# A change to a kernel

A Trainium2 kernel in raw Bass. Each change is traced through the code before it is run; then its result is given, and at the end why.

## The inputs

From the reference program:

~~~python
kernel_name = 'mk_conv_preact_d2_conv_nchw256_r2_f67811'
~~~

The reference program's inputs, by name, type and shape:

~~~text
x: float32 [2, 128, 128, 128]
L0_conv_qkv_w: float32 [384, 128]
L0_conv_qkv_b: float32 [384]
L0_conv_proj_w: float32 [128, 128]
L0_conv_proj_b: float32 [128]
L0_conv_bias_table: float32 [961, 8]
L1_conv_value_proj_w: float32 [128, 128]
L1_conv_value_proj_b: float32 [128]
L1_conv_offset_mask_w: float32 [216, 128]
L1_conv_offset_mask_b: float32 [216]
L1_conv_output_proj_w: float32 [128, 128]
L1_conv_output_proj_b: float32 [128]
~~~

## The kernel

This version passes the check below. Parts that the changes do not touch are left out, as marked.

~~~python
from contextlib import ExitStack
import concourse.bass as bass
from concourse import mybir
ALU = mybir.AluOpType
ACT = mybir.ActivationFunctionType
AX = mybir.AxisListType
F32 = mybir.dt.float32
BF16 = mybir.dt.bfloat16
I32 = mybir.dt.int32
U32 = mybir.dt.uint32
U16 = mybir.dt.uint16
B, C, H, W = 2, 128, 128, 128
PIX = H * W
P = 128
WS = 16
# ... lines 16 to 55 left out
HALVES = COLS // 2
# ... lines 57 to 62 left out
RING_O = 8
EPOCH = 4
EPOCHS = GROUPS // EPOCH
RING_E = 2
KI = COLS * KG
KE = EPOCH * KI
BLOCK = 16
LINES = EPOCH * COLS
# ... lines 71 to 74 left out
V_FIRST, V_LAST = 12, 24
AHEAD_OFF = LEAD + 1
def count(n):
    return max(n, 0) + 1 if isinstance(n, int) else n + 1
class Spot:
    def __init__(self, q, half, epoch, place):
        self.q, self.half, self.epoch, self.place = q, half, epoch, place
    def on(self, d):
        to = self.place + d
        return Spot(self.q + d, self.half + to // 2 - self.place // 2, self.epoch + to // EPOCH - self.place // EPOCH,
                    to % RING_O)
    def epoch_slot(self):
        return self.place // EPOCH
    def has(self, d):
        return not isinstance(self.q, int) or 0 <= self.q + d < GROUPS
def ends_epoch(s, d):
    return (s.place + d) % EPOCH == EPOCH - 1
def first_spot(q):
    return Spot(q, q // 2, q // EPOCH, q % RING_O)
def start_counts(eng, sems):
    for s in sems:
        eng.sem_inc(s, 1)
def group_matrix(nc, pool, ctx, mat, ready):
# ... lines 98 to 143 left out
class Fixed:
    def __init__(self, nc, ctx):
        def sb(name, shape, dt=F32):
            return ctx.enter_context(nc.sbuf_tensor(name, shape, dt))
# ... lines 148 to 226 left out
def attention(nc, x, w_qkv, b_qkv, bv_row, rel_rev, attended, rel_rows, parts_dram, info_out, far_sums, vals, fixed, late_weights,
              b_om):
    with ExitStack() as ctx:
        def sb(name, shape, dt=F32):
            return ctx.enter_context(nc.sbuf_tensor(name, shape, dt))
        counted = []
        def sem(name):
            counted.append(ctx.enter_context(nc.semaphore(name)))
            return counted[-1]
        wqkv_sb = sb("wqkv_sb", [P, 3 * C])
        bqkv_sb = sb("bqkv_sb", [P, 3])
        bqn_sb = sb("bqn_sb", [P, 1])
        bv_sb = sb("bv_sb", [P, C])
# ... lines 240 to 264 left out
        on = sb("on", [P, 4, 2, C])
# ... lines 266 to 270 left out
        s_ps = ctx.enter_context(nc.psum_tensor("s_ps", [P, 2, 2, NT], F32))
        pt_ps = ctx.enter_context(nc.psum_tensor("pt_ps", [P, 3, 2, NT], F32))
        o_ps = ctx.enter_context(nc.psum_tensor("o_ps", [P, 2 * NT], F32))
        x_ps = ctx.enter_context(nc.psum_tensor("x_ps", [P, 2 * NH * VA], F32))
        qkv_ps = ctx.enter_context(nc.psum_tensor("qkv_ps", [P, 512], F32))
        x_view = x_ps[:].rearrange("p (a h c) -> p a h c", a=2, h=NH)
        weights_in = sem("weights_in")
# ... lines 278 to 308 left out
        v_read = sem("v_read")
        split_step = sem("split_step")
        parts_out = sem("parts_out")
        stack_in = sem("stack_in")
        s_done = sem("s_done")
        max_done = sem("max_done")
        exp_done = sem("exp_done")
        t_done = sem("t_done")
        t_read_v = sem("t_read_v")
        t_read_a = sem("t_read_a")
        pv_done = sem("pv_done")
        recip_done = sem("recip_done")
        o_read = sem("o_read")
        x_done = sem("x_done")
        norm_done = sem("norm_done")
        y_out = [sem("y_out0"), sem("y_out1")]
        sp_passed = sem("sp_passed")
        pool_passed = sem("pool_passed")
        dve_passed = sem("dve_passed")
        block = ctx.enter_context(nc.Block())
        T_BANK = (0, 1, 2, 1)
        NSTAT = PIX // 2048
        x_chan = x.rearrange("b c h w -> b c (h w)")
        def token_rows(dram, p, w, half):
            strip = p // 4
            at = strip * (WS * W * C) + half * (NT // 2 // WS * W * C) + ((p % 4) * 2 + w) * (WS * C)
# ... lines 335 to 350 stand in the diff
                sp.dma_start(dst, src).then_inc(rows_out, 16)
            for n in range(2, NSTAT):
                load_stats(n)
            for n in range(6):
                if n >= 2:
                    sp.wait_ge(chunk_in[n % 2], count(16 * (n // 2)))
                sp.dma_start(strips[:, n * CHUNK:(n + 1) * CHUNK],
                             x_chan[0][:, n * CHUNK:(n + 1) * CHUNK]).then_inc(chunk_in[n % 2], 16)
            sp.wait_ge(rows_out, count(16 * WS))
            for yq in range(WS):
                half, row = yq // 8, yq % 8
                src = bass.AP(rel_rows.tensor, rel_rows.offset + (WS - 1 - yq) * WS,
                              [[NH * REL * WS, WS], [REL * WS, NH], [1, NT]])
                sp.dma_start(nbias[row * WS:(row + 1) * WS, :, half, :], src).then_inc(bias_in, 16)
# ... lines 365 to 374 left out
            def restack(p, par):
# ... lines 376 to 378 left out
                for t, (tq, tk) in enumerate(TERMS):
                    for qk_i, part in ((0, tq), (1, tk)):
                        row = 3 * 2 * 2 * NT
                        src = bass.AP(parts_dram.tensor,
                                      parts_dram.offset + par * P * row + (part * 2 + qk_i) * 2 * NT,
                                      [[row, HD], [HD * row, NH], [1, 2 * NT]])
                        sp.dma_start(stack[t * HD:(t + 1) * HD, par, qk_i], src).then_inc(stack_in, 16)
# ... lines 386 to 427 left out
            for t, src in (*late_weights, (bom[:], b_om.partition_broadcast(P))):
                sp.dma_start(t, src).then_inc(w_in, 16)
            for col in (*range(PAD), *range(PAD + W, XP)):
                sp.dma_start(at(vals, col * YP * C, [[NOTHING, YP * C // NOTHING], [1, NOTHING]]),
                             nothing[0:YP * C // NOTHING, :]).then_inc(pad_out, 16)
            for row in (0, PAD + H):
                sp.dma_start(at(vals, (PAD * YP + row) * C, [[YP * C, W], [1, PAD * C]]),
                             nothing[:, 0:PAD * C]).then_inc(pad_out, 16)
            pair(PAIRS - 1, 1, left=0)
            store(PAIRS - 1, 0, 1)
            store(PAIRS - 1, 1, 1)
            for par in range(2):
                sp.wait_ge(y_out[par], count(64 * (PAIRS // 2)))
            sp.wait_ge(far_cleared, count(16 * PAIRS))
            sp.wait_ge(pad_out, count(16 * (XP - W + 2)))
        @block.gpsimd
        def _(pool):
            identity_matrix(nc, pool, ident, id_ready)
            group_matrix(nc, pool, ctx, gmat, gmat_ready)
            nc.gpsimd.memset(va[:], 0.0).then_inc(va_ones, 1)
            pool.wait_ge(va_ones, count(1))
            nc.gpsimd.memset(va[:, :, :, :, HD:HD + 1], 1.0).then_inc(va_ones, 1)
            nc.gpsimd.memset(nothing[:], 0.0).then_inc(no_ready, 1)
            sample_info(nc, pool, info[:], info_int, info_step)
            scratch = probT[:].rearrange("p n a k -> p (n a k)")
            fixed_tiles(nc, pool, fixed, scratch, consts)
            def normalise(p, par):
                pool.wait_ge(chunk_in[par], count(16 * (p // 2 + 2)))
                pool.wait_ge(chunk_in[1 - par], count(16 * (p // 2 + 2 + par)))
                src = strips[:, bass.ds(((p // 4) % 2) * (WS * W) + (p % 4) * 2 * WS, (WS - 1) * W + 2 * WS)]
                src = bass.AP(src.tensor, src.offset, [src.ap[0], [W, WS], [WS, 2], [1, WS]])
                dst = xraw[:].rearrange("p (w r c) -> p r w c", w=2, r=WS)
                pool.wait_ge(xn_ready, count(p))
                pool.sem_inc(pool_passed, 1)
                nc.gpsimd.tensor_copy(dst, src).then_inc(win_copied, 1)
# ... lines 463 to 488 left out
            split(0)
            normalise(1, 1)
            split(1)
            with pool.Fori(0, PAIRS // 4 - 1) as i:
                for par in range(2):
                    normalise(2 * i + 2 + par, par)
                    split(2 * i + 2 + par)
            pool.wait_ge(gn_ready, count(4))
            with pool.Fori(0, PAIRS // 4) as i:
                for par in range(2):
                    normalise(2 * i + PAIRS // 2 + par, par)
                    split(2 * i + PAIRS // 2 + par)
            fixed_bias(nc, pool, fixed, bom, bom_parts, w_in, bias_split)
        @block.tensor
        def _(pe):
            pe.wait_ge(weights_in, count(48))
            pe.wait_ge(id_ready, count(2))
            pe.wait_ge(gmat_ready, count(3))
            def group_sums(b):
                pe.wait_ge(gn_step, count(3 * b + 3))
                nc.tensor.matmul(x_ps[:, HD + 2:HD + 4], gmat[:], ex[:], start=True, stop=True).then_inc(gn_sum, 1)
                pe.wait_ge(gn_coef, count(9 * b + 1))
            group_sums(0)
            def proj_q(p, par):
                pe.wait_ge(xn_ready, count(p + 1))
                pe.wait_ge(k_read, count(p))
                pe.wait_ge(v_read, count(p - 1))
                nc.tensor.matmul(qkv_ps[:], wqkv_sb[:, 0:C], xn[:, par, :], start=True, stop=True).then_inc(q_done, 1)
            def proj_k(p, par):
                pe.wait_ge(q_read, count(p + 1))
                nc.tensor.matmul(qkv_ps[:], wqkv_sb[:, C:2 * C], xn[:, par, :], start=True, stop=True) \
                  .then_inc(k_done, 1)
            def proj_v(p, par):
                pe.wait_ge(k_read, count(min(p + 2, PAIRS) if isinstance(p, int) else p + 2))
                for n in range(4):
                    mm = nc.tensor.matmul(qkv_ps[:, n * C:(n + 1) * C], xn[:, par, n * P:(n + 1) * P],
                                          wqkv_sb[:, 2 * C:3 * C], start=True, stop=True)
# ... lines 526 to 601 left out
                pair(2 * i + 1, 1)
                pair(2 * i + 2, 0)
            group_sums(1)
            with pe.Fori(0, (PAIRS - 4 - STAT_PAIRS) // 2) as i:
                pair(2 * i + STAT_PAIRS + 1, 1)
                pair(2 * i + STAT_PAIRS + 2, 0)
            pair(PAIRS - 3, 1)
            pair(PAIRS - 2, 0, left=1)
            pair(PAIRS - 1, 1, left=0)
            for n in range(SLOTS - T_LAG, SLOTS):
                turn(PAIRS - 1, n)
            weigh(PAIRS - 1, 3, 1)
            turn_out(2 * PAIRS - 1, 1)
        @block.scalar
        def _(act):
            def root(b):
                act.wait_ge(gn_ready, count(2 * b + 1))
                nc.scalar.activation(gv[:, 1:2], gv[:, 0:1], ACT.Sqrt).then_inc(gn_root, 1)
            root(0)
            act.wait_ge(weights_in, count(48))
            nc.scalar.mul(bqn_sb[:], bqkv_sb[:, 0:1], -SCALE).then_inc(bq_neg, 1)
            act.wait_ge(bq_neg, count(1))
            def read_q(p):
                act.wait_ge(q_done, count(p + 1))
                act.wait_ge(split_step, count(4 * p))
                nc.scalar.activation(qk[:, 0, :], qkv_ps[:], ACT.Identity, bias=bqn_sb[:, 0:1],
                                     scale=-SCALE).then_inc(q_read, 1)
            def read_k(p):
                act.wait_ge(k_done, count(p + 1))
                nc.scalar.activation(qk[:, 1, :], qkv_ps[:], ACT.Identity, bias=bqkv_sb[:, 1:2]).then_inc(k_read, 1)
# ... lines 632 to 668 left out
            root(1)
            act.wait_ge(gn_root, count(2))
            nc.scalar.activation(spare[:], gv[:, 1:2], ACT.Exp, scale=-1.0)
            with act.Fori(0, (PAIRS - 4 - STAT_PAIRS) // 2) as i:
                pair(2 * i + STAT_PAIRS + 1)
                pair(2 * i + STAT_PAIRS + 2)
            pair(PAIRS - 3)
            pair(PAIRS - 2, left=1)
            pair(PAIRS - 1, left=0)
            for m in range(SLOTS - READ_LAG_A, SLOTS):
                if m % 2 == 0:
                    read_turned(PAIRS - 1, m)
            read_o(2 * PAIRS - 1, 1)
        @block.vector
        def _(dve):
            def scales(b):
                nc.vector.bn_aggr(mv[:], bn[:].rearrange("p a b -> p (a b)")).then_inc(gn_step, 1)
                dve.wait_ge(gn_step, count(3 * b + 1))
                nc.vector.tensor_copy(ex[:, 0:1], mv[:, 0:1]).then_inc(gn_step, 1)
                nc.vector.scalar_tensor_tensor(out=ex[:, 1:2], in0=mv[:, 0:1], scalar=mv[:, 0:1], in1=mv[:, 1:2],
                                               op0=ALU.mult, op1=ALU.add).then_inc(gn_step, 1)
                dve.wait_ge(gn_sum, count(b + 1))
                group_scales(nc, dve, x_ps[:, HD + 2:HD + 4], gst, gv, gn[:, b, 0:1], gn[:, b, 1:2], gn_coef, 9 * b,
                             gn_ready, 2 * b, gn_root, b)
            for n in range(NSTAT):
                dve.wait_ge(st_in[n % 2], count(16 * (n // 2 + 1)))
                for m in range(4):
                    ins = nc.vector.bn_stats(bn[:, 4 * n + m, :], stats_in[:, n % 2, m * 512:(m + 1) * 512])
                ins.then_inc(st_used, 1)
            dve.wait_ge(st_used, count(NSTAT))
# ... lines 699 to 705 left out
            dve.wait_ge(weights_in, count(48))
            def read_v(p, par):
                dve.wait_ge(v_done, count(p + 1))
                dve.wait_ge(pv_done, count(4 * (p - 1)))
                nc.vector.tensor_tensor(va[:, par, :, :, 0:HD],
                                        qkv_ps[:].rearrange("p (n h c) -> p n h c", n=4, h=NH),
                                        bv_sb[:].rearrange("p (h c) -> p h c", h=NH).unsqueeze(1)
# ... lines 713 to 780 left out
def deformable(nc, x, attended, fixed, vals, off_out, key_out, info_out, far_sums, out):
    with ExitStack() as ctx:
        def sb(name, shape, dt=F32):
            return ctx.enter_context(nc.sbuf_tensor(name, shape, dt))
        counted = []
        def sem(name):
            counted.append(ctx.enter_context(nc.semaphore(name)))
            return counted[-1]
# ... lines 789 to 803 left out
        off = sb("off", [P, RING_O, COLS, KG, 3])
# ... lines 805 to 817 left out
        mf = sb("mf", [P, RING_O, COLS, KG])
# ... lines 819 to 846 left out
        om_ps = ctx.enter_context(nc.psum_tensor("om_ps", [P, 2, 512], F32))
        sum_ps = ctx.enter_context(nc.psum_tensor("sum_ps", [P, 2, COLS * H], F32))
        wt_ps = ctx.enter_context(nc.psum_tensor("wt_ps", [P, HALVES, 512], F32))
        out_ps = ctx.enter_context(nc.psum_tensor("out_ps", [P, COLS * H], F32))
        few_ps = ctx.enter_context(nc.psum_tensor("few_ps", [P, 512], F32))
        cnt_ps, a_ps = few_ps[:, 0:8], few_ps[:, 8:16]
        x_in = [sem(f"x_in{n}") for n in range(4)]
        att_in = [sem(f"att_in{n}") for n in range(ATTS)]
        a_done = sem("a_done")
        a_read = sem("a_read")
# ... lines 857 to 889 left out
        ssum_ready = sem("ssum_ready")
        f_in = [sem("f_in0"), sem("f_in1")]
        t_done = sem("dt_done")
        out_done = sem("out_done")
        res_ready = sem("res_ready")
        stored = [sem("stored0"), sem("stored1")]
        sp_passed = sem("d_sp_passed")
        pool_passed = sem("d_pool_passed")
        dve_passed = sem("d_dve_passed")
        act_passed = sem("d_act_passed")
        far_step = ctx.enter_context(nc.semaphore("far_step"))
        gathered = ctx.enter_context(nc.semaphore("gathered"))
        fetched = ctx.enter_context(nc.semaphore("fetched"))
        scattered = ctx.enter_context(nc.semaphore("scattered"))
        off_stored = sem("off_stored")
        block = ctx.enter_context(nc.Block())
        x_chan = x.rearrange("b c h w -> b c (h w)")
        out_chan = out.rearrange("b c h w -> b c (h w)")
        X_IN = 4
        lines = x1[:].rearrange("p (y x) -> p y x", x=W)
        NA = H // COLS
        LOADS = ((W + AHEAD_V + 1) // 2, (W + AHEAD_V) // 2)
        def at(dram, offset, dims):
            return bass.AP(dram.tensor, dram.offset + offset, dims)
        def tap_pieces(par, r):
            to = min(TAPS - 2, RING - (COLS * par + r)) if COLS * par + r != COLS else TAPS - 1
            return (0, to), (to, TAPS)
        def each_group(eng, body):
            for q in range(RING_O):
                body(first_spot(q))
            with eng.Fori(0, GROUPS // RING_O - 2) as i:
                for u in range(RING_O):
                    body(Spot(RING_O * i + RING_O + u, RING_O // 2 * i + (RING_O + u) // 2,
                              RING_O // EPOCH * i + (RING_O + u) // EPOCH, u))
            for q in range(GROUPS - RING_O, GROUPS):
                body(first_spot(q))
        def each_step(eng, body):
            for v in range(V_FIRST):
                body(v, v % VROWS, v // VROWS)
            with eng.Fori(0, (V_LAST - V_FIRST) // VROWS) as i:
                for u in range(VROWS):
                    body(VROWS * i + V_FIRST + u, u, i + V_FIRST // VROWS)
            for v in range(V_LAST, GROUPS):
# ... lines 933 to 940 stand in the diff
                        sp.wait_ge(a_done, count(b * NA + a))
                    sp.dma_start(att[:, a % ATTS], at(attended, (b * NA + a) * (COLS * W * C), [[C, P], [W * C, COLS], [1, C]])) \
# ... lines 943 to 949 stand in the diff
                    sp.wait_ge(res_ready, count(b * GROUPS + s.q + 1))
                    if not isinstance(s.q, int):
                        sp.sem_inc(sp_passed, 1)
                    sp.wait_ge(stored[s.place % 2], count(16 * (b * (GROUPS // 2) + s.half)))
                    if not isinstance(s.q, int):
                        sp.sem_inc(sp_passed, 1)
                    sp.dma_start(at(out, b * (C * PIX) + s.q * (COLS * W), [[PIX, P], [1, COLS * W]]),
                                 x1[:, bass.ds(s.q * (COLS * W), COLS * W)]) \
                      .then_inc(stored[s.place % 2], 16)
                def next_lines(s):
                    sp.wait_ge(stored[s.place % 2], count(16 * (b * (GROUPS // 2) + s.half + 1)))
                    if not isinstance(s.q, int):
                        sp.sem_inc(sp_passed, 1)
                    if isinstance(s.q, int):
                        load_lines(b + 1, s.q)
                    else:
                        n = s.place % X_IN
                        sp.wait_ge(x_in[n], count(16 * ((b + 1) * (NA // X_IN) + s.epoch)))
                        sp.sem_inc(sp_passed, 1)
                        sp.dma_start(x1[:, bass.ds(s.q * (COLS * W), COLS * W)],
# ... lines 970 to 981 stand in the diff
                def load_column(n, slot, earlier):
                    sp.wait_ge(v_in[slot % 2], count(16 * earlier))
                    sp.sem_inc(sp_passed, 1)
                    sp.dma_start(vring[:, slot], at(vals, n * (YP * C), [[C, P], [1, TAPS * C]])) \
                      .then_inc(v_in[slot % 2], 16)
                def store_offsets(s):
                    n = b * GROUPS + s.q
                    sp.wait_ge(off_ready, count(n + 1))
                    sp.sem_inc(sp_passed, 1)
                    sp.wait_ge(far_done, count(b * EPOCHS + s.epoch + 1))
                    sp.sem_inc(sp_passed, 1)
                    sp.wait_ge(off_stored, count(16 * (n + RING_O)))
                    sp.dma_start(at(off_out[s.epoch_slot()], s.place % EPOCH * (COLS * W * KG * 3),
                                    [[KG * 3, P], [W * KG * 3, COLS], [1, KG * 3]]),
                                 off[:, s.place].rearrange("p r k t -> p r (k t)")).then_inc(off_stored, 16)
                def store_found(s):
                    n, par = b * GROUPS + s.q, s.place % 2
                    sp.wait_ge(det_step, count(3 * n + 3))
                    if not isinstance(s.q, int):
                        sp.sem_inc(sp_passed, 1)
                    sp.wait_ge(found_out[par], count(16 * (b * (GROUPS // 2) + s.half)))
                    if not isinstance(s.q, int):
                        sp.sem_inc(sp_passed, 1)
                    sp.dma_start(at(key_out[s.epoch_slot()], s.place % EPOCH * (COLS * W * KG), [[KG, P], [W * KG, COLS], [1, KG]]),
                                 found[:, par]).then_inc(found_out[par], 16)
                def load_keys(s):
                    n = b * EPOCHS + s.epoch
                    for par in range(2):
                        sp.wait_ge(found_out[par], count(16 * (b * (GROUPS // 2) + EPOCH // 2 * (s.epoch + 1))))
                        if not isinstance(s.q, int):
                            sp.sem_inc(sp_passed, 1)
                    sp.wait_ge(far_done, count(n + 1))
                    if not isinstance(s.q, int):
                        sp.sem_inc(sp_passed, 1)
                    sp.wait_ge(keys_in, count(16 * n))
                    if not isinstance(s.q, int):
# ... lines 1018 to 1029 left out
                def store_values(v, slot, turn):
# ... lines 1031 to 1033 left out
                    if isinstance(v, int) and 0 <= v - 2 < LEAD:
                        store_found(first_spot(v - 2))
                    if isinstance(v, int) and v == EPOCH + 2:
                        load_keys(first_spot(EPOCH - 1))
                    if isinstance(v, int) and 0 <= v - EPOCH < LEAD:
                        store_offsets(first_spot(v - EPOCH))
                    if isinstance(v, int) and V_FIRST - ATTS <= v < V_FIRST:
                        n = v - V_FIRST + ATTS
# ... lines 1042 to 1051 left out
                def columns(s):
                    for r in range(COLS):
# ... lines 1054 to 1057 left out
                        if r == 1 and s.has(LEAD):
                            store_offsets(s.on(LEAD))
                        if r == 1 and s.has(-1):
                            load_far(s.on(-1))
                        if r == 2 and s.has(LEAD):
                            store_found(s.on(LEAD))
                        if r == 2 and s.has(-RES_LAG - 1):
                            store_lines(s.on(-RES_LAG - 1))
                        if r == 3 and s.has(LEAD) and ends_epoch(s, LEAD):
                            load_keys(s.on(LEAD))
                        if r == 3 and s.has(-RES_LAG - 2) and b + 1 < B:
                            next_lines(s.on(-RES_LAG - 2))
                each_group(sp, columns)
                load_far(first_spot(GROUPS - 1))
                if b + 1 < B:
                    sp.wait_ge(prod_ready, count(2 * (b + 1) * W))
                    for a in range(ATTS):
                        sp.dma_start(att[:, a], at(attended, ((b + 1) * NA + a) * (COLS * W * C),
                                                   [[C, P], [W * C, COLS], [1, C]])).then_inc(att_in[a], 16)
                for q in range(GROUPS - RES_LAG - 1, GROUPS):
                    store_lines(first_spot(q))
                if b + 1 < B:
                    for q in range(GROUPS - RES_LAG - 2, GROUPS):
                        next_lines(first_spot(q))
            for par in range(2):
                sp.wait_ge(stored[par], count(16 * B * (GROUPS // 2)))
        @block.gpsimd
        def _(pool):
            pool.sem_inc(far_done, RING_E)
            with pool.Fori(0, B) as b:
                with pool.Fori(0, NA // X_IN) as i:
                    for n in range(X_IN):
                        pool.wait_ge(x_in[n], count(16 * (b * (NA // X_IN) + i + 1)))
                        pool.sem_inc(pool_passed, 1)
                        rows = lines[:, bass.ds((X_IN * i + n) * COLS, COLS), :]
                        nc.gpsimd.tensor_tensor(rows, rows, bproj_sb[:].unsqueeze(1).to_broadcast([P, COLS, W]),
                                                ALU.add).then_inc(b_added, 1)
                pool.wait_ge(g_sq, count(2 * b + 2))
                pool.sem_inc(pool_passed, 1)
                def normalise(v):
                    if v >= XVS:
                        pool.wait_ge(v_done, count(b * GROUPS + v - XVS + 2))
                        pool.sem_inc(pool_passed, 1)
                        if v - XVS < AHEAD_OFF:
# ... lines 1102 to 1122 left out
                def gather(dst, src, index, signal, offset=0):
                    pool.indirect_dma_start(out=dst, out_offset=None, in_=src,
# ... lines 1125 to 1168 left out
                def far_rest(e, slot):
                    with pool.Fori(0, EPOCH) as u:
# ... lines 1171 to 1187 left out
                with pool.Fori(0, EPOCHS // RING_E) as i:
                    for slot in range(RING_E):
# ... lines 1190 to 1193 left out
                        with pool.If(n_rounds > 0):
                            pool.wait_ge(off_stored, count(16 * (b * GROUPS + EPOCH * (e + 1) + RING_O)))
# ... lines 1196 to 1202 left out
                            with pool.Fori(0, n_rounds) as t:
                                restart()
                                def look_ahead():
                                    then(nc.gpsimd.tensor_copy(pos[:].unsqueeze(2), far_at[:, slot, :, bass.ds(t + 1, 1)]))
                                    look_up()
                                far_round(far[:, slot, bass.ds(t, 1)], look_ahead)
                            pool.wait_ge(fetched, 32)
                            clear(fetched)
                            with pool.If(n_rounds > 7):
                                far_rest(e, slot)
                            pool.wait_ge(scattered, 16)
                            clear(scattered)
                        pool.sem_inc(far_done, 1)
        @block.tensor
        def _(pe):
            pe.sem_inc(a_done, ATTS - 1)
            pe.sem_inc(v_done, 1)
            pe.sem_inc(sum_done, 2 * 2)
            pe.sem_inc(t_done, RING_F)
            with pe.Fori(0, B) as b:
                with pe.Fori(0, NA // ATTS) as i:
                    for place in range(ATTS):
                        a = b * NA + ATTS * i + place
                        pe.wait_ge(att_in[place], count(16 * (b * (NA // ATTS) + i + 1)))
                        pe.wait_ge(a_read, count(a))
                        for r in range(COLS):
                            mm = nc.tensor.matmul(sum_ps[:, place % 2, r * W:(r + 1) * W], att[:, place, r, :], wproj_sb[:],
                                                  start=True, stop=True)
                        mm.then_inc(a_done, 1)
                pe.wait_ge(g_step, count(3 * b + 3))
                nc.tensor.matmul(a_ps[:, 0:2], gmat[:], ex[:], start=True, stop=True).then_inc(g_sum, 1)
                def offsets(q, src):
                    n = b * GROUPS + q
                    if not isinstance(q, int) or q >= AHEAD_OFF:
                        pe.wait_ge(xn_ready, count(b * (GROUPS - AHEAD_OFF) + q - AHEAD_OFF + 1))
                    pe.wait_ge(off_ready, count(n))
                    for half in range(HALVES):
                        nc.tensor.matmul(om_ps[:, half, 0:2 * OM].rearrange("p (r o) -> p r o", r=2), bom_ones[:],
                                         bom_rows[:].unsqueeze(1).to_broadcast([P, 2, OM]), start=True, stop=False)
                        for r in range(2):
                            mm = nc.tensor.matmul(om_ps[:, half, r * OM:(r + 1) * OM], src[:, 2 * half + r, :],
                                                  wom_sb[:], start=False, stop=(r == 1))
                    mm.then_inc(om_done, 1)
                def weights(q, half):
                    n = b * GROUPS + q
                    pe.wait_ge(tt_ready, count(n + 1))
                    if not isinstance(q, int) or q > 0:
                        pe.wait_ge(prod_ready, count(2 * (b * W + COLS * q + 2 * half + 2 - COLS)))
                    nc.tensor.matmul(wt_ps[:, half, 0:2 * TAP_W], bom_ones[:], no_col[:].to_broadcast([P, 2 * TAP_W]),
                                     start=True, stop=False)
                    acc = wt_ps[:, half, 0:2 * TAP_W].rearrange("p (r a k) -> p r a k", r=2, a=TAPS)
                    for jx in range(3):
                        for jy in range(3):
                            mm = nc.tensor.matmul(acc[:, :, jx:jx + KS, jy * G:(jy + KS) * G], ident[:],
                                                  tt[:, jx, jy, 2 * half:2 * half + 2].rearrange(
                                                      "p r (a k) -> p r a k", a=KS),
                                                  start=False, stop=(jx + jy == 4))
                    mm.then_inc(wt_ready, 1)
# ... lines 1261 to 1277 left out
                        mm.then_inc(sum_done, 1)
                def turn(s):
                    par = s.place % 2
                    pe.wait_ge(f_in[par], count(16 * (b * (GROUPS // 2) + s.half + 1)))
                    for r in range(COLS):
                        mm = nc.tensor.matmul(sum_ps[:, par, r * H:(r + 1) * H], fsum[:, s.place % RING_F, r, :], ident[:],
                                              start=False, stop=(r == COLS - 1), is_transpose=True)
                    mm.then_inc(t_done, 1)
                def project(s):
                    n = b * GROUPS + s.q
                    pe.wait_ge(ssum_ready, count(n + 2))
                    pe.wait_ge(res_ready, count(n))
                    nc.tensor.matmul(out_ps[:], wout_sb[:], ssum[:, s.place % RING_S], start=True, stop=True) \
# ... lines 1291 to 1297 stand in the diff
                    taps(s.q, par, 1)
                    if s.has(LEAD - 1) and ends_epoch(s, LEAD - 1):
                        count_far(s.on(LEAD - 1).epoch)
                    if s.has(1):
                        weights(s.on(1).q, 0)
                    taps(s.q, par, 2)
                    if s.has(-LAG):
                        turn(s.on(-LAG))
                    if s.has(LEAD + 1):
                        offsets(s.on(LEAD + 1).q, xn[:, (s.place + LEAD + 1) % 2])
                    taps(s.q, par, 3)
                def value(v, slot, turn):
                    par = slot % 2
                    if isinstance(v, int) and v >= V_LAST:
                        pe.wait_ge(vn_late, count(b * (GROUPS - V_LAST) + v - V_LAST + 1))
                    else:
                        pe.wait_ge(vn_ready[par], count(b * (V_LAST // 2) + turn * (VROWS // 2) + slot // 2 + 1))
                    pe.wait_ge(vrow_ready, count(b * GROUPS + v))
                    for r in range(COLS):
                        mm = nc.tensor.matmul(sum_ps[:, par, r * C:(r + 1) * C], xv[:, slot, r, :], wvalue_sb[:],
                                              start=True, stop=True)
                    mm.then_inc(v_done, 1)
                    if isinstance(v, int):
                        if v < AHEAD_OFF:
                            offsets(v, xv[:, slot])
# ... lines 1323 to 1329 stand in the diff
                for q in range(GROUPS - 2 * LAG, GROUPS):
                    project(first_spot(q))
        @block.scalar
        def _(act):
            act.sem_inc(ssum_ready, 1)
            with act.Fori(0, B) as b:
                act.wait_ge(g_sq, count(2 * b + 1))
                nc.scalar.activation(gv[:, 1:2], gv[:, 0:1], ACT.Sqrt).then_inc(g_root, 1)
                act.wait_ge(g_sq, count(2 * b + 2))
                def normalise(q, par, older):
                    act.wait_ge(om_done, count(older))
                    src = lines[:, q * COLS:(q + 1) * COLS, :] if isinstance(q, int) else \
                        lines[:, bass.ds(q * COLS, COLS), :]
                    nc.scalar.activation(xn[:, par], src, ACT.Identity, bias=gn[:, 1:2],
                                         scale=gn[:, 0:1]).then_inc(xn_ready, 1)
                def xy(t):
                    return t.rearrange("p r (t k) -> p r t k", t=2)
                def xy_off(s):
                    return off[:, s.place].rearrange("p r k t -> p r t k")[:, :, 0:2, :]
                def read_offsets(s):
                    n = b * GROUPS + s.q
                    act.wait_ge(om_done, count(n + 1))
                    act.wait_ge(off_stored, count(16 * (n + 1)))
                    act.sem_inc(act_passed, 1)
                    nc.scalar.copy(off[:, s.place].rearrange("p (h r) k t -> p h (r k t)", h=HALVES),
# ... lines 1355 to 1369 left out
                def read_sums(q, place):
                    n = b * GROUPS + q
                    act.wait_ge(t_done, count(n + 1 + RING_F))
                    if not isinstance(q, int) or q >= RING_S:
                        act.wait_ge(out_done, count(n - 1))
                    nc.scalar.copy(ssum[:, place], sum_ps[:, place % 2]).then_inc(ssum_ready, 1)
                def group(s):
                    if s.has(LEAD):
                        read_offsets(s.on(LEAD))
                    if s.has(LEAD + 1):
                        normalise(s.on(LEAD + 1).q, (s.place + LEAD + 1) % 2, b * GROUPS + s.q + LEAD)
                    if s.has(2):
                        hats(s.on(2))
                    if s.has(-LAG):
                        read_sums(s.on(-LAG).q, (s.place - LAG) % RING_S)
                def value(v, slot, turn):
                    if slot % 2 == 0 and (not isinstance(v, int) or v < V_LAST):
                        if not isinstance(v, int) or v >= XVS:
                            act.wait_ge(v_done, count(b * GROUPS + v - XVS + 2))
                            if not isinstance(v, int):
# ... lines 1390 to 1392 left out
                        src = lines[:, v * COLS:(v + 1) * COLS, :] if isinstance(v, int) else \
                            lines[:, bass.ds(v * COLS, COLS), :]
                        nc.scalar.activation(xv[:, slot], src, ACT.Identity, bias=gn[:, 1:2],
                                             scale=gn[:, 0:1]).then_inc(vn_ready[0], 1)
                    if isinstance(v, int):
                        if 0 <= v - 1 < LEAD:
                            read_offsets(first_spot(v - 1))
                        if V_FIRST - 3 <= v < V_FIRST:
                            hats(first_spot(0), range(2 * (v - V_FIRST + 3), 2 * (v - V_FIRST + 3) + 2))
                        if v == V_LAST:
                            hats(first_spot(1))
                each_step(act, value)
                act.wait_ge(v_done, count((b + 1) * GROUPS + 1))
                each_group(act, group)
                read_sums(GROUPS - 1, (GROUPS - 1) % RING_S)
        @block.vector
        def _(dve):
            for ahead in (a_read, vrow_ready):
                dve.sem_inc(ahead, 1)
            NORM, STEPS = 9, 1
            with dve.Fori(0, B) as b:
                with dve.Fori(0, NA // 2) as i:
                    for par in range(2):
                        ai = 2 * i + par
                        a = b * NA + ai
                        dve.wait_ge(a_done, count(a + ATTS))
                        dve.wait_ge(b_added, count(a + 1))
                        rows = x1[:, bass.ds(ai * (COLS * W), COLS * W)]
                        nc.vector.tensor_tensor(rows, sum_ps[:, par], rows, ALU.add).then_inc(a_read, 1)
                        dve.wait_ge(a_read, count(a + 2))
                        nc.vector.bn_stats(bn[:, bass.ds(ai, 1), :].rearrange("p a b -> p (a b)"), rows) \
                          .then_inc(x1_ready, 1)
                dve.wait_ge(x1_ready, count(NA * (b + 1)))
# ... lines 1426 to 1434 left out
                def find_far(s):
                    n = b * GROUPS + s.q
                    u, par = s.place % EPOCH, s.place % 2
# ... lines 1438 to 1472 left out
                def tap_terms(s):
                    n = b * GROUPS + s.q
                    c = b * (NORM + STEPS * GROUPS) + NORM + STEPS * s.q
                    dve.wait_ge(hat_ready, count(3 * n + 3))
                    dve.wait_ge(det_step, count(3 * n + 2))
                    nc.vector.tensor_tensor(my[:], hat[:, :, :, KG:], mf[:, s.place].unsqueeze(1)
                                            .to_broadcast([P, 3, COLS, KG]), ALU.mult).then_inc(coef_step, 1)
                    dve.wait_ge(coef_step, count(c + 1))
                    dve.wait_ge(wt_ready, count(2 * n))
                    for jx in range(3):
                        ins = nc.vector.tensor_tensor(tt[:, jx], hat[:, jx, :, 0:KG].unsqueeze(1)
                                                      .to_broadcast([P, 3, COLS, KG]), my[:], ALU.mult)
                    ins.then_inc(tt_ready, 1)
# ... lines 1486 to 1500 left out
                def result(q):
                    n = b * GROUPS + q
                    dve.wait_ge(out_done, count(n + 1))
                    dst = lines[:, q * COLS:(q + 1) * COLS, :] if isinstance(q, int) else \
                        lines[:, bass.ds(q * COLS, COLS), :]
                    nc.vector.scalar_tensor_tensor(out=dst, in0=out_ps[:].rearrange("p (r y) -> p r y", y=H),
                                                   scalar=bout_sb[:, 0:1], in1=dst, op0=ALU.add,
                                                   op1=ALU.add).then_inc(res_ready, 1)
                def group(s):
                    par = s.place % 2
                    ended = s.has(LEAD - 1) and ends_epoch(s, LEAD - 1)
                    products(s.q, par, 0)
                    if ended:
                        flags(s.on(LEAD - 1))
# ... lines 1515 to 1521 stand in the diff
                        read_counts(s.on(LEAD - 1))
                    if s.has(-RES_LAG):
                        result(s.on(-RES_LAG).q)
                    products(s.q, par, 3)
                def value(v, slot, turn):
                    if isinstance(v, int) and 0 <= v - 2 < LEAD:
                        find_far(first_spot(v - 2))
                    dve.wait_ge(v_done, count(b * GROUPS + v + 2))
                    dve.wait_ge(vrow_out[slot], count(b * (4 * GROUPS) + 16 * turn))
                    nc.vector.tensor_tensor(vrow[:, slot], sum_ps[:, slot % 2].rearrange("p (r c) -> p r c", c=C),
# ... lines 1532 to 1544 stand in the diff
def program(nc, x, w_qkv, b_qkv, bv, rel, w_proj, b_proj, w_value, b_value, w_om, b_om, w_out, b_out, out):
    attended = nc.dram_tensor("attended", (B, H, W, C), F32, kind="Internal").ap()
    rel_rows = nc.dram_tensor("rel_rows", (WS, NH * REL * WS), F32, kind="Internal").ap()
    parts_dram = nc.dram_tensor("parts_dram", (2, P, 3 * 2 * 2 * NT), BF16, kind="Internal").ap()
    vals = nc.dram_tensor("vals", (XP, YP, C), F32, kind="Internal").ap()
    off_out = [nc.dram_tensor(f"off_out{n}", (P * KE, 3), F32, kind="Internal").ap() for n in range(RING_E)]
    key_out = [nc.dram_tensor(f"key_out{n}", (P * KE,), F32, kind="Internal").ap() for n in range(RING_E)]
    info_out = nc.dram_tensor("info_out", (KE, INFO), F32, kind="Internal").ap()
    far_sums = nc.dram_tensor("far_sums", (B * PIX * G, CG), F32, kind="Internal").ap()
    with ExitStack() as ctx:
        fixed = Fixed(nc, ctx)
        late_weights = [(fixed.wproj[:], w_proj), (fixed.wvalue[:], w_value), (fixed.wom[:], w_om), (fixed.wout[:], w_out),
                        (fixed.bout[:], b_out), (fixed.bproj[:], b_proj.partition_broadcast(P)),
                        (fixed.bvalue[:], b_value.partition_broadcast(P))]
        attention(nc, x, w_qkv, b_qkv, bv, rel, attended, rel_rows, parts_dram, info_out, far_sums, vals, fixed,
# ... lines 1560 to 1562 left out
def kernel(x, L0_conv_qkv_w, L0_conv_qkv_b, L0_conv_proj_w, L0_conv_proj_b, L0_conv_bias_table,
# ... lines 1564 to 1574 left out
    arrays = {
        "x": layout(x),
        "w_qkv": layout(L0_conv_qkv_w, 1, 0),
        "b_qkv": layout(np.asarray(L0_conv_qkv_b).reshape(3, C), 1, 0),
# ... lines 1579 to 1595 left out
~~~

## The check

Each version is built for the chip and then run in the instruction-level simulator with its race detector on. The run must end, and the outputs must be finite and agree with the reference within bounds. A version can fail by a data race, a semaphore race, a deadlock, NaN or inf, wrong values, a read of memory that it has not written, or a refusal by the build. The simulator fills memory that was never written with NaN and refuses most reads of bytes that still belong to an earlier tile.

## Change 1, to the kernel above

~~~diff
--- before.py
+++ after.py
@@ -335,16 +335,16 @@
             return bass.AP(dram.tensor, dram.offset + at, [[W * C, NT // 2 // WS], [C, WS], [1, C]])
         @block.sync
         def _(sp):
-            start_counts(sp, counted)
-            for t, src in ((wqkv_sb, w_qkv), (bqkv_sb, b_qkv)):
-                sp.dma_start(t[:], src).then_inc(weights_in, 16)
-            sp.dma_start(bv_sb[:], bv_row.partition_broadcast(P)).then_inc(weights_in, 16)
             def load_stats(n):
                 if n >= 2:
                     sp.wait_ge(st_used, count(n - 1))
                 sp.dma_start(stats_in[:, n % 2, :], x_chan[0][:, n * 2048:(n + 1) * 2048]).then_inc(st_in[n % 2], 16)
             for n in range(2):
                 load_stats(n)
+            start_counts(sp, counted)
+            for t, src in ((wqkv_sb, w_qkv), (bqkv_sb, b_qkv)):
+                sp.dma_start(t[:], src).then_inc(weights_in, 16)
+            sp.dma_start(bv_sb[:], bv_row.partition_broadcast(P)).then_inc(weights_in, 16)
             for xq in range(WS):
                 src = bass.AP(rel_rev.tensor, rel_rev.offset + WS - 1 - xq, [[REL, NH * REL], [1, WS]])
                 dst = rel_rows[xq].rearrange("(r k) -> r k", k=WS)
@@ -933,8 +933,6 @@
                 body(v, v % VROWS, v // VROWS)
         @block.sync
         def _(sp):
-            start_counts(sp, counted)
-            sp.sem_inc(off_stored, 16 * RING_O)
             for b in range(B):
                 def load_attended(a):
                     if b > 0 or a >= ATTS:
@@ -943,7 +941,8 @@
                       .then_inc(att_in[a % ATTS], 16)
                 def load_lines(image, a):
                     n, earlier = a % X_IN, image * (NA // X_IN) + a // X_IN
-                    sp.wait_ge(x_in[n], count(16 * earlier))
+                    if earlier:
+                        sp.wait_ge(x_in[n], count(16 * earlier))
                     sp.dma_start(x1[:, a * (COLS * W):(a + 1) * (COLS * W)],
                                  at(x, image * (C * PIX) + a * (COLS * W), [[PIX, P], [1, COLS * W]])).then_inc(x_in[n], 16)
                 def store_lines(s):
@@ -970,12 +969,14 @@
                                      at(x, (b + 1) * (C * PIX) + s.q * (COLS * W), [[PIX, P], [1, COLS * W]])) \
                           .then_inc(x_in[n], 16)
                 if b == 0:
-                    for a in range(2):
+                    for a in range(X_IN):
+                        load_attended(a)
                         load_lines(0, a)
-                    for a in range(NA):
+                    start_counts(sp, counted)
+                    sp.sem_inc(off_stored, 16 * RING_O)
+                    for a in range(X_IN, NA):
+                        load_lines(0, a)
                         load_attended(a)
-                        if a + 2 < NA:
-                            load_lines(0, a + 2)
                 else:
                     for a in range(ATTS, NA):
                         load_attended(a)
@@ -1291,7 +1292,8 @@
                       .then_inc(out_done, 1)
                 def group(s):
                     par = s.place % 2
-                    weights(s.q, 1)
+                    if not isinstance(s.q, int) or s.q > 0:
+                        weights(s.q, 1)
                     taps(s.q, par, 0)
                     if s.has(-2 * LAG):
                         project(s.on(-2 * LAG))
@@ -1323,7 +1325,8 @@
                         if v == V_LAST:
                             count_far(0)
                         if v == V_LAST:
-                            weights(0, 0)
+                            for half in range(HALVES):
+                                weights(0, half)
                 each_step(pe, value)
                 each_group(pe, group)
                 turn(first_spot(GROUPS - 1))
@@ -1515,7 +1518,7 @@
                     if s.has(LEAD):
                         find_far(s.on(LEAD))
                     products(s.q, par, 1)
-                    if s.has(1):
+                    if s.has(1) and (not isinstance(s.q, int) or s.q > 0):
                         tap_terms(s.on(1))
                     products(s.q, par, 2)
                     if ended:
@@ -1532,13 +1535,14 @@
                                             bvalue_sb[:].unsqueeze(1).to_broadcast([P, COLS, C]),
                                             ALU.add).then_inc(vrow_ready, 1)
                     if isinstance(v, int):
-                        if v == 2 * EPOCH - 1:
+                        if v == V_FIRST - 2:
                             flags(first_spot(EPOCH - 1))
                         if v == V_LAST + 1:
                             read_counts(first_spot(0))
                         if v == V_FIRST - 1:
                             tap_terms(first_spot(0))
                 each_step(dve, value)
+                tap_terms(first_spot(1))
                 each_group(dve, group)
                 for q in range(GROUPS - RES_LAG, GROUPS):
                     result(q)
~~~

### Trace

1. The diff, hunk by hunk.
- Attention `sync`: `load_stats(0)` and `load_stats(1)` (buffer `stats_in`, semaphores `st_in[0..1]`) now issue before `start_counts(sp, counted)` and the weight DMAs (`weights_in`).
- Deformable `sync`: `start_counts` and `sem_inc(off_stored, 16 * RING_O)` move into the `b == 0` branch, after four `load_attended` and four `load_lines` calls.
- `load_lines`: the wait on `x_in[n]` is skipped when `earlier` is 0.
- Later loads: order becomes lines(a), attended(a) for a = 4..31.
- PE: `weights(0, 1)` moves from group 0 to value step `V_LAST` (`wt_ps` half 1, `wt_ready`).
- DVE: `tap_terms(1)` moves from group 0 to before `each_group` (`my`, `tt`, `coef_step`, `tt_ready`).
- DVE: `flags(first_spot(3))` moves from v = 7 to v = 10.

2. Can SP stall in attention before it gives the starting 1? `load_stats` waits only for `n >= 2`, so the two moved DMAs wait on nothing. `st_in[0]` gets 16 from the DMA and 1 from SP, in either order. The reader waits `count(16 * (n // 2 + 1))`, which is 17 for n = 0. Both contributions are needed for 17, so no partial set of DMA increments can pass it. The Trainium skill's DMA page says only the full 16 means all data landed; 17 implies the full 16.

3. Can a second DMA on `st_in[0]` supply the missing counts? `load_stats(2)` comes after `start_counts` in SP's program and waits `st_used` at `count(1)` = 2. That needs SP's 1 and DVE's increment for n = 0, issued after DVE passed `st_in[0] >= 17`. Only one DMA per semaphore is in flight. The order is closed by the `st_used` wait.

4. `weights_in` still gets its starting 1 before its three DMAs; readers use `count(48)` = 49. Unchanged apart from time.

5. Deformable, the four early loads. `load_lines(0, a)`, a = 0..3: `earlier` = 0 + a // 4 = 0, so the wait for 1 is gone; kept, it would have stalled SP on its own later increment. `load_attended(a)` waits only `if b > 0 or a >= ATTS`. The value of `ATTS` is in a left-out line. With `ATTS` of 4 or more, none of the four waits. With 2, SP would stop at a = 2 on `a_done`, since PE needs `att_in[0] >= 17`, including SP's 1. The printed lines do not give the value, and nothing printed shows it below 4.

6. Values on `x_in[0]`: first DMA 16, SP 1, total 17. Pool's first wait is `count(16)` = 17. `load_lines(0, 4)` has `earlier` = 1 and waits 17 before adding 16 more. Middle, a = 16: `earlier` 4, wait 65. Last on that semaphore for image 0's lines, a = 28: `earlier` 7, wait 113, bringing it to 129. No printed wait on `x_in` or `att_in` asks for just 1 any more, so early DMA increments cannot stand in for the starting 1.

7. `att_in[0]` with four slots: PE waits 17. The next load into the slot, a = 4, waits `a_done` at 5 = PE's advance of 3, SP's 1, and one completed tile; that tile's matmuls came after PE's wait. The slot is free and the semaphore quiet.

8. Does the new order of lines and attended create a cycle? `load_lines(0, a)` for a >= 4 waits only for the earlier line DMA on that semaphore. `load_attended(a)` needs tile a-4 from PE; PE needs DVE two tiles back (`a_read`), hence lines a-6, already issued. No ring of waits.

9. Who owns `x1` and `attended` before these early DMAs? `attended` was stored under `y_out`, and SP waited `count(64 * (PAIRS // 2))` on both at the end of attention. SP's own queue reaches the loads only afterwards. `start_counts` carried no wait, so moving it removes no ordering.

10. `off_stored`: its first store is in a later step of SP, after the advance of 128. ACT's first wait is `count(16)` = 17, met only after the advance. Order unchanged.

11. PE `weights(0, 0)` and `weights(0, 1)` at v = 24. Both wait `tt_ready` at `count(n + 1)`: 2 in image 0, 34 in image 1, supplied by `tap_terms(first_spot(0))` on DVE at v = 11. Each half has its own 512-column bank, so `start=True` on one clears no bits of the other. `wt_ready` rises in the same order, half 0 then half 1.

12. In image 1, may half 1 still be read by image 0's products? q = 0 has no `prod_ready` wait. But `tt_ready` 34 comes from a DVE instruction after all image 0 products, and the Trainium skill's PSUM page calls the VectorE queue strict FIFO. DVE's value steps before it also wait for `v_done` of image 1. `res_ready` and the results stand between as well. The bank is idle when PE writes.

13. `tap_terms(1)` before the groups: `hat_ready` at count(6) = 7 comes from ACT's `hats(first_spot(1))` at v = 24; `det_step` at count(5) from `find_far` at v = 3. `coef_step` takes c = 9 + 1 and waits 11, after NORM 9, `tap_terms(0)` and the starting 1: the sequence of increments is unchanged. It overwrites `tt` after `wt_ready` count(2) = 3, which needs both halves of group 0.

14. Is that a deadlock? DVE now waits for weights half 1 before group 0. In the old place that half was issued in PE's group 0; now PE issues it at v = 24 and needs only `tt_ready` of group 0. PE's later value steps need `vrow_ready`, which DVE gives in `value` before reaching `tap_terms(1)`. So the moved `tap_terms` closes no cycle.

15. Next trips: group 0 on DVE skips `tap_terms`; group 1 runs `tap_terms(2)` waiting `wt_ready` 5, met by `weights(1, 0)` in PE's group 0 and `weights(1, 1)` at the start of group 1. `weights(1, 0)` needs `tt_ready` 3 and `prod_ready` count(4): columns 0 and 1 consumed. The last group has no `s.has(1)`. Each term is made once.

16. `flags(3)` at v = 10: `find_far(3)` ran at v = 5. Its reader `count_far(0)` is at PE's v = 24. `find_far(v - 2)` at v = 8..10 would now precede it only if LEAD exceeds 6; the bodies of `flags` and `find_far` are left out, so buffer reuse there cannot be followed further.

17. Weighing: no printed line yields a fault. The riskiest new access is `tap_terms(1)` overwriting `tt` right after the value steps, closed by `dve.wait_ge(wt_ready, count(2 * n))` with both halves of group 0 now issued at `V_LAST`. The remaining doubt is the unseen `ATTS` and the `flags` body. The forecast is a pass.

Verdict before the run: it passes the check (chance of passing: 80 in 100).

### Result

The version failed with a semaphore race.

~~~text
SemaphoreRace: SP (I-5807) increments semaphore 163:a_read from 1 to 2 and is not ordered after PE (I-10828)'s wait for it >= 1, which can be met by DVE (I-17212) (incremented it to 1) and also by this update: on hardware the wait may pass after either.
~~~

## Trying a fix

PE's wait is `pe.wait_ge(a_read, count(a))` with a = 0, so at least 1. Two increments can meet it: DVE's advance, `dve.sem_inc(ahead, 1)`, and SP's starting 1, which the message sees going from 1 to 2. Before the change every `att_in` DMA followed `start_counts`, so PE's wait for 17 on `att_in[0]` ordered all starting counts first. Moving `start_counts` behind the loads leaves only SP's increment of `att_in[0]` as evidence, and `counted` lists `att_in` before `a_read`. `b_added` likely has the same slip: it is declared in a left-out line, and two Pool increments can meet DVE's wait for 2. A repair can give `x_in` and `att_in` their 1 after those semaphores. Reversing the list does this for both and keeps the early loads.

~~~diff
--- before.py
+++ after.py
@@ -973,5 +973,5 @@
                         load_attended(a)
                         load_lines(0, a)
-                    start_counts(sp, counted)
+                    start_counts(sp, counted[::-1])
                     sp.sem_inc(off_stored, 16 * RING_O)
                     for a in range(X_IN, NA):
~~~

PE needs SP's 1 to reach 17 on `att_in[0]`; in reverse order that 1 follows the one on `a_read`. Pool's first wait on `x_in[0]` likewise follows `b_added`, if that is declared after `x_in`. All totals stay the same, and no SP wait lies between the early loads and the counts. The remaining risks are that unseen declaration and a later fault hidden by this one, in the moved `flags`, `weights` or `tap_terms`. Chance of passing: 85 in 100.

The patched version passed the check.

The run confirms that the reversed starting counts clear the reported race; the patched version was not run on a chip. The patch puts SP's 1 on `a_read` before its 1 on `att_in[0]`, and so before PE's first wait on `a_read`, and it keeps the early loads. It quiets the check without changing what the kernel computes: tile 0 needs no earlier read, so PE's first wait guarded nothing that the late 1 could spoil. The place of `b_added` in `counted` was a guess at left-out lines, which no run tested alone. DVE's own `dve.sem_inc(ahead, 1)` has no printed order against PE's first wait, as before the change; SP's 1 alone already meets that wait, so no further wait is needed.

## Why change 1 failed

The deciding rule is settled from the tools' source: an increment that a wait for at least a count did not count, and that could meet it in place of one it counted, is safe only when ordered after the wait or after the increments it counted. An increment already ordered before the wait raises no such question, and that protected these lines before the change.

For this pair only the checker objects, by the code (not run on a chip). A missing SP one merely lowers a counter, and PE's tile 0 needs no earlier read; tile 1 asks for 2 and would only be held longer.

The trace in hindsight. Step 9 is the false step: "`start_counts` carried no wait, so moving it removes no ordering." Program order on SP, followed by a DMA that PE waits for, was itself the ordering. Step 6 came close, looking for waits that ask for just 1, but searched only `x_in` and `att_in`, the semaphores of the moved DMAs, although `start_counts` increments every entry of `counted`.

Step 7 quoted the advance on `a_done` but never asked the same of `a_read`, which DVE also advances. Step 13 has a smaller slip: with c = 10, `dve.wait_ge(coef_step, count(c + 1))` waits for 12, not 11, because the instruction's own increment counts too; the fault does not turn on it. The numbers 113 and 129 on `x_in[0]` hold for image 0's lines; the "four slots" of step 7 rests on an unprinted `ATTS`.

To carry over. When starting increments are moved behind a DMA whose completion another engine waits for, check every semaphore in that group, above all those on which a wait can be met by another engine's increments without the starting 1. Such a 1, where it could stand in for an increment that the wait counted, has to be ordered before the wait, after it, or after the increments that it counted.
